# A change to a kernel

A Trainium2 kernel in raw Bass. Each change is traced through the code before it is run; then its result is given, and at the end why.

## The inputs

From the reference program:

~~~python
kernel_name = 'mk_macaron_d1_jaxref_r8_d56d55'
_drawn_inputs = setup_inputs
def setup_inputs(seed: int=0):
    np.random.seed(seed)
    _w = jnp.asarray
    def _L0_attn_setup():
        import jax, jax.numpy as jnp
        import numpy as np
        import math
        N_EMBD = 128
        N_HEAD = 16
        BLOCK_SIZE = 128
        B, T = (4, 128)
        key = jax.random.key(seed)
        ks = jax.random.split(key, 7)
        C = N_EMBD
        return {'x': jax.random.normal(ks[0], (B, T, C), dtype=jnp.float32), 'Wqk': jax.random.normal(ks[1], (C, 2 * C), dtype=jnp.float32) * 0.02, 'bqk': jnp.zeros((2 * C,), dtype=jnp.float32), 'Wgate': jax.random.normal(ks[2], (C, N_HEAD), dtype=jnp.float32) * 0.02, 'bgate': jnp.zeros((N_HEAD,), dtype=jnp.float32), 'Wproj': jax.random.normal(ks[3], (C, C), dtype=jnp.float32) * 0.02, 'bproj': jnp.zeros((C,), dtype=jnp.float32)}
    _L0_attn_in = _L0_attn_setup()
    def _L0_ffn_setup():
        import jax, jax.numpy as jnp
        import numpy as np
        B, T, D, E = (4, 128, 128, 8)
        HD = 4 * D
        key = jax.random.key(seed)
        k1, k2, k3, k4 = jax.random.split(key, 4)
        std = 0.5 * D ** (-0.5)
        bound = 3.0 ** 0.5 * std
        x = jax.random.normal(k1, (B, T, D), dtype=jnp.float32)
        router_w = jax.random.normal(k2, (E, D), dtype=jnp.float32) * 0.02
        expert_fc = jax.random.uniform(k3, (E, D, HD), dtype=jnp.float32, minval=-bound, maxval=bound)
        expert_proj = jax.random.normal(k4, (E, D, HD), dtype=jnp.float32) * 0.02
        return {'x': x, 'router_w': router_w, 'expert_fc': expert_fc, 'expert_proj': expert_proj}
    _L0_ffn_in = _L0_ffn_setup()
    _d = {'L0_attn_x': _L0_attn_in['x'], 'L0_attn_Wqk': _L0_attn_in['Wqk'], 'L0_attn_bqk': _L0_attn_in['bqk'], 'L0_attn_Wgate': _L0_attn_in['Wgate'], 'L0_attn_bgate': _L0_attn_in['bgate'], 'L0_attn_Wproj': _L0_attn_in['Wproj'], 'L0_attn_bproj': _L0_attn_in['bproj'], 'L0_ffn_router_w': _L0_ffn_in['router_w'], 'L0_ffn_expert_fc': _L0_ffn_in['expert_fc'], 'L0_ffn_expert_proj': _L0_ffn_in['expert_proj']}
    _x0 = _d['L0_attn_x']
    _d['L0_attn_x'] = jax.random.normal(jax.random.fold_in(jax.random.key(seed), 1), (8, 512, 128), dtype=_x0.dtype)
    del _x0
    return _d
def setup_inputs(seed=0):
    import zlib
    import numpy as np
    out = dict(_drawn_inputs(seed))
    spreads = {'L0_attn_bqk': (0.0, 0.8), 'L0_attn_bgate': (0.0, 0.8), 'L0_attn_bproj': (0.0, 0.1)}
    factors = {'L0_attn_Wqk': 8.0, 'L0_attn_Wgate': 8.0, 'L0_attn_Wproj': 8.0}
    for name, (base, spread) in spreads.items():
        noise = np.random.default_rng([zlib.crc32(name.encode()), seed]).standard_normal(out[name].shape)
        drawn = base * np.exp(spread * noise) if base else spread * noise
        out[name] = jnp.asarray(drawn.astype(out[name].dtype))
    for name, factor in factors.items():
        out[name] = (out[name] * factor).astype(out[name].dtype)
    return out
~~~

## The kernel

This version passes the check below. Parts that the changes do not touch are left out, as marked.

~~~python
import concourse.bass as bass
from concourse import mybir
from contextlib import ExitStack
B, T, C = 8, 512, 128
N_TILES = B * T // 128
N_HEADS, HEAD = 16, 8
WINDOWS = [max(4, 128 // 2 ** h) for h in range(N_HEADS)]
DENSE = 4
LIGHT = N_HEADS - DENSE
LC = LIGHT * HEAD
SHIFTS = 4
E, HID = 8, 512
KT = HID // 128
SEG = ((slice(0, 18), slice(18, N_TILES)), (slice(0, 20), slice(20, N_TILES)))
SEG_TILES = [[s.stop - s.start for s in segs] for segs in SEG]
MOST = max(max(n) for n in SEG_TILES) + 1
NB = 40
NBS = [[ns[0] + E, NB] for ns in SEG_TILES]
FULL = [ns[0] - (E - 1) for ns in SEG_TILES]
# ... lines 20 to 36 left out
ROW = 2 * C + 1
# ... lines 38 to 43 left out
BANK_COLS = [sum(128 + PREV[h] for h in (0, 1)), sum(128 + PREV[h] for h in (2, 3))]
# ... lines 45 to 47 left out
CONST = {"ident": 128, "below": 128, "first_of_ties": E, "block_no": max(max(n) for n in NBS), "full_blocks": MOST,
         "token": N_TILES, "head_scale": DENSE, "mask_first": DENSE * 128, "mask_rest": sum(BANK_COLS), "light_mask": LIGHT * 8}
# ... lines 50 to 53 left out
CONST_COLS = _at
SOON = CONST_AT["mask_first"][0]
def macaron(nc, x_in, w_qkg, b_qkg, w_q4, w_k4, b_q4, b_k4, w_proj, b_proj, w_router, w_fc, w_out, consts, out):
# ... lines 57 to 60 left out
    with ctx:
        def sb(name, shape, dt=f32):
            return ctx.enter_context(nc.sbuf_tensor(name, shape, dt))
        def sem(name):
            return ctx.enter_context(nc.semaphore(name))
        bank = [ctx.enter_context(nc.psum_tensor(f"bank{i}", [128, 512], f32)) for i in range(8)]
# ... lines 67 to 69 left out
        rows = sb("rows", [128, N_TILES, ROW])
        xn, x, token = rows[:, :, 0:C], rows[:, :, C:2 * C], rows[:, :, 2 * C]
        late = sb("late", [128, N_TILES * C + 2 * DENSE * 256])
        yg = late[:, 0:N_TILES * C].rearrange("p (n c) -> p n c", c=C)
        P = late[:, N_TILES * C:].rearrange("p (u s k) -> p u s k", u=2, k=128)
# ... lines 75 to 92 left out
        cst = sb("cst", [128, CONST_COLS])
        ones = sb("ones", [128, max(128, E * MOST)])
        identb = sb("identb", [128, 128], bf16)
        maskb = sb("maskb", [128, DENSE * 128 + sum(BANK_COLS)], bf16)
        def const(name):
            a, b = CONST_AT[name]
            return cst[:, a:b]
        ident = const("ident")
# ... lines 101 to 145 left out
        qkg = sb("qkg", [128, 2, 4, QKG])
        ks = sb("ks", [128, 2, SHIFTS, 4, LC])
        ks4 = sb("ks4", [128, 2, SHIFTS, 4, HEAD])
        prod = sb("prod", [128, SHIFTS, 4, LC])
        prod4 = sb("prod4", [128, SHIFTS, 4, HEAD])
        part = sb("part", [128, 4, LC, SHIFTS])
        part4 = sb("part4", [128, 4, HEAD, SHIFTS])
        sc = sb("sc", [128, 4, LIGHT, 8])
        scm = sb("scm", [128, 8 * 4 * LIGHT])
        pl = sb("pl", [128, 8 * 4 * LIGHT])
        pl4 = pl[:, :].rearrange("p (t h s) -> p t h s", s=8, t=4)
        osh = sb("osh", [128, 4, LC])
        nmax = sb("nmax", [128, 4, DENSE])
        PT = sb("PT", [128, 2, SLOTS, 128])
        v_side = sb("v_side", [128, 2, 3, (DENSE - 1) * HV])
        gl = sb("gl", [128, 4, N_HEADS])
        ge = sb("ge", [128, 2, 4, N_HEADS])
        gsum = sb("gsum", [128, 4])
        dg = sb("dg", [128, 4, N_HEADS])
        lmax, gmax, o4 = small["lmax"], small["gmax"], small["o4"]
        den = small["den"].rearrange("p (t h) -> p t h", t=4)
        rc = small["rc"].rearrange("p (t h) -> p t h", t=4)
        fac_l = small["fac_l"].rearrange("p (t h) -> p t h", t=4)
        fac_d = sb("fac_d", [128, 4, DENSE])
        gated = fcb[:, 0, :].rearrange("p (t c) -> p t c", t=4)
        gT = fcb[:, 1, :]
        rows_d = nc.dram_tensor("rows_d", [NB * 128, C], f32, kind="Internal")
        late_rows_d = nc.dram_tensor("late_rows_d", [NB * 128, ROW], f32, kind="Internal")
        y_d = nc.dram_tensor("y_d", [NB * 128, C], f32, kind="Internal")
        k_d = nc.dram_tensor("k_d", [PAD + B * T, LC], f32, kind="Internal")
        x_v = x_in.rearrange("b t c -> (b t) c").rearrange("(n p) c -> p n c", p=128)
        out_rows = out.rearrange("b t c -> (b t) c")
        x_in_s = [sem(f"x_loaded{n}") for n in range(len(X_IN))]
        const_s = sem("constants_loaded")
        late_const_s = sem("masks_loaded")
        route_w_s = sem("router_weights_loaded")
        ffn_w_s = sem("expert_weights_loaded")
        att_w_s = sem("attention_weights_loaded")
        cleared_s = sem("buffers_cleared")
        ones_s = sem("side_ones_set")
        zero_s = sem("dram_padding_zeroed")
        no_row_s = sem("row_without_token_ready")
        no_token_s = sem("rows_without_token_stored")
        xid_s = [sem(f"late_rows_loaded{n}") for n in range(5)]
        masks_s = sem("masks_cast")
        step_s = sem("vector_step")
        xres_s = sem("residual_updated")
        mean_s = sem("means_ready")
        cent_s = sem("rows_centred")
        sq_s = sem("squares_ready")
        var_s = sem("squares_summed")
        rstd_s = sem("spread_known")
        eps_s = sem("variance_ready")
        root_s = sem("inverse_root_ready")
        norm_s = sem("rows_normalised")
        rt_px_s = sem("route_rows_transposed")
        rt_T_s = sem("route_transposes_copied")
        logit_s = sem("logits_ready")
        read_s = sem("logits_read")
        hot_s = sem("expert_choice_ready")
        so_far_s = sem("running_counts_ready")
        centring_s = sem("centring_matrices_ready")
        wc_px_s = sem("router_weights_centred")
        wrc_s = sem("router_weights_copied")
# ... lines 210 to 215 stand in the diff
        st_s = [sem(f"block_stored{n}") for n in range(2)]
        px_s = sem("pair_transposed")
        xT_s = sem("pair_transpose_copied")
        h_s = sem("hidden_ready")
        r_s = sem("relu_ready")
        hT_s = sem("hidden_squared")
        py_s = sem("block_output_ready")
        y_s = sem("block_output_copied")
        bias_s = sem("output_bias_added")
        bq_s = sem("query_bias_scaled")
        xb_s = sem("batch_normalised")
        a_px_s = sem("batch_transposed")
        a_xT_s = sem("batch_transpose_copied")
        q_s = sem("dense_queries_ready")
        k_s = sem("dense_keys_ready")
        qkT_s = sem("dense_qk_copied")
        qkg_p_s = sem("qkg_ready")
        qkg_s = sem("qkg_biased")
        kw_s = sem("keys_written")
        ks_s = [sem(f"shifted_keys_loaded{n}") for n in range(2)]
        v_side_s = [sem(f"side_values_loaded{n}") for n in range(2)]
        s_s = sem("dense_scores_ready")
        nmax_s = sem("dense_max_ready")
        p_s = sem("dense_probs_ready")
        pt_s = sem("dense_probs_transposed")
        ptc_s = sem("dense_probs_copied")
        pv_s = sem("dense_outputs_ready")
        lprod_s = sem("light_products_ready")
        lsc_s = sem("light_scores_ready")
        lp_s = sem("light_probs_ready")
        lpart_s = sem("light_parts_ready")
        gl_s = sem("gate_logits_ready")
        ge_s = sem("gates_ready")
        gated_s = sem("gated_ready")
        gp_s = sem("gated_transposed")
        gT_s = sem("gated_copied")
        proj_s = sem("projection_ready")
# ... lines 253 to 261 stand in the diff
            return a[:, 0:E * k].rearrange("p (e t) -> p e t", e=E)
        def batch(i):
            return slice(4 * i, 4 * i + 4)
        def squares_for(n):
            return early_sq if n < len(LN1) else sq
        def len_of(tiles):
            return tiles.stop - tiles.start
        def runs(lo, hi, alone):
            cuts = sorted({lo, hi, *(c for a in alone for c in (a, a + 1) if lo <= c <= hi)})
            return list(zip(cuts, cuts[1:]))
        def ahead(i, n, k):
            i, n = i + (n + k) // UNITS, (n + k) % UNITS
            return (i, n) if i < B else None
        def unit(n):
            if n == 0:
                return 0, [(h, h * 128, 128) for h in range(DENSE)]
            t, k = (n + 1) // 2, (n - 1) % 2
            return t, [(h, SCORE_AT[h][1], 128 + PREV[h]) for h in (2 * k, 2 * k + 1)]
        def slots(n):
            return range(1, DENSE + 1) if n == 0 else range(3) if n % 2 else range(3, SLOTS)
        block = ctx.enter_context(nc.Block())
        def normalise_batch(eng, i):
            eng.wait_ge(root_s, len(SEG[0]) + [4 * i < tiles.stop for tiles in LN2].index(True))
            if i:
                eng.wait_ge(a_px_s, i)
            eng.tensor_tensor(xb[:, :, :], xn[:, ds(i * 4, 4), :],
                              rstd[:, ds(i * 4, 4)].unsqueeze(2).to_broadcast([128, 4, C]), ALU.mult).then_inc(xb_s, 1)
        def light_products(eng, i, u):
            lq = qkg[:, u, :, LQ:LQ + LC]
            eng.wait_ge(ks_s[u], (i // 2 + 1) * 32 * SHIFTS)
            if i:
                eng.wait_ge(lsc_s, i)
            eng.tensor_tensor(prod4[:, :, :, :], ks4[:, u, :, :, :],
                              lq[:, :, 0:HEAD].unsqueeze(1).to_broadcast([128, SHIFTS, 4, HEAD]), ALU.mult)
            for s in range(SHIFTS):
                ins = eng.tensor_tensor(prod[:, s, :, :], ks[:, u, s, :, :], lq, ALU.mult)
            ins.then_inc(lprod_s, 1)
        def light_parts(eng, i, u):
            eng.wait_ge(lp_s, i + 1)
            eng.tensor_tensor(part4[:, :, :, :].rearrange("p t d s -> p s t d"), ks4[:, u, :, :, :],
                              pl4[:, :, 0, 0:SHIFTS].rearrange("p t s -> p s t").unsqueeze(3).to_broadcast(
                                  [128, SHIFTS, 4, HEAD]), ALU.mult)
            for s in range(SHIFTS):
                ins = eng.tensor_tensor(part[:, :, :, s].rearrange("p t (h d) -> p (t h) d", d=HEAD),
                                        ks[:, u, s, :, :].rearrange("p t (h d) -> p (t h) d", d=HEAD),
                                        pl4[:, :, :, SHIFTS + s].rearrange("p t h -> p (t h)").unsqueeze(2).to_broadcast(
                                            [128, 4 * LIGHT, HEAD]), ALU.mult)
            ins.then_inc(lpart_s, 1)
        def normalise(eng, f, r, tiles):
            eng.wait_ge(*r)
            for t in range(tiles.start, tiles.stop):
                ins = eng.tensor_scalar(xn[:, t, :], x[:, t, :], rowsum[:, t:t + 1], rstd[:, t:t + 1], ALU.add, ALU.mult)
            ins.then_inc(norm_s, 1)
        @block.sync
        def _(sp):
            for n, tiles in enumerate(X_IN):
                sp.dma_start(x[:, tiles, :], x_v[:, tiles, :]).then_inc(x_in_s[n], 16)
            sp.dma_start(cst[:, SOON:], consts[:, SOON:]).then_inc(late_const_s, 16)
            sp.wait_ge(cleared_s, 9)
            for k in range(2):
                sp.dma_start(rows_d[k * NP * 128:(k + 1) * NP * 128, :].rearrange("(p n) c -> p n c", p=128),
                             yg[:, 0:NP, :]).then_inc(zero_s, 16)
            sp.dma_start(k_d[0:PAD, :], yg[0:PAD, 0, 0:LC]).then_inc(zero_s, 16)
            sp.dma_start(fc[:, :, :], w_fc.rearrange("e d h -> d e h")).then_inc(ffn_w_s, 16)
            sp.dma_start(wo[:, :, :, :].rearrange("p e k d -> p (e k) d"),
                         w_out.rearrange("e (k p) d -> p (e k) d", p=128)).then_inc(ffn_w_s, 16)
            for dst, src in ((wqkg, w_qkg), (bqkg, b_qkg.to_broadcast([128, QKG - DENSE]))):
                sp.dma_start(dst[:, 0:DK], src[:, 0:DK]).then_inc(att_w_s, 16)
                sp.dma_start(dst[:, DK:LK].rearrange("p (h d) -> p h d", d=HV)[:, :, 0:HEAD],
                             src[:, LC:LC + DENSE * HEAD].rearrange("p (h d) -> p h d", d=HEAD)).then_inc(att_w_s, 16)
                sp.dma_start(dst[:, LK:QKG], src[:, LC + DENSE * HEAD:QKG - DENSE]).then_inc(att_w_s, 16)
            for dst, src in ((wq4, w_q4), (wk4, w_k4), (bq4, b_q4), (bk4, b_k4), (wproj, w_proj)):
                sp.dma_start(dst[:, :], src).then_inc(att_w_s, 16)
            sp.dma_start(bproj[:, :], b_proj.to_broadcast([128, C])).then_inc(att_w_s, 16)
            def load(f, j):
                src = late_rows_d[ds(j * 256, 256), 0:C] if f else rows_d[ds(j * 256, 256), :]
                sp.dma_start(xs[:, :, :], src.rearrange("(u p) c -> p u c", p=128)).then_inc(ld_s, 16)
            def load_late(f, k):
                if f:
                    a, b = LATE[k]
                    sp.dma_start(xid[:, a:b, :], late_rows_d[a * 128:b * 128, C:].rearrange("(n p) c -> p n c", p=128)
                                 ).then_inc(xid_s[k], 16)
            def store(f, j, v):
                if f:
                    return
                sp.wait_ge(y_s, 2 * j + v + 1)
                sp.dma_start(y_d[ds(j * 256 + v * 128, 128), :], ys[:, v, :]).then_inc(st_s[v], 16)
            def ffn(f):
                def step(j, first=False, last=False):
                    if not first:
                        store(f, j - 1, 1)
                    if not last:
# ... lines 354 to 359 stand in the diff
                sp.wait_ge(px_s, NP * f + 1)
                load(f, 1)
                load_late(f, 1)
                step(0, first=True)
                near = CROSS[f] - 2
                with sp.Fori(1, near) as j:
                    step(j)
                sp.wait_ge(scat_s[1], 16 * placed(f, 1))
                for k in range(3):
                    step(near + k)
                    load_late(f, 2 + k)
                with sp.Fori(near + 3, NP - 2) as j:
                    step(j)
                step(NP - 2, last=True)
                step(NP - 1, last=True)
                store(f, NP - 1, 1)
            def keys(i, u):
                sp.wait_ge(qkg_s, 2 * i + 2)
                sp.dma_start(k_d[ds(i * T + PAD, T), :].rearrange("(t p) c -> p t c", p=128),
                             qkg[:, u, :, LK:LK + LC]).then_inc(kw_s, 16)
                sp.wait_ge(kw_s, i * 16 + 16)
                for s in range(SHIFTS):
                    sp.dma_start(ks[:, u, s, :, :],
                                 k_d[ds(i * T + (PAD + s + 1 - SHIFTS), T), :].rearrange("(t p) c -> p t c", p=128)
                                 ).then_inc(ks_s[u], 16)
                for s in range(SHIFTS):
                    sp.dma_start(ks4[:, u, s, :, :],
                                 k_d[ds(i * T + (PAD + s + 1 - 2 * SHIFTS), T), 0:HEAD].rearrange(
                                     "(t p) c -> p t c", p=128)).then_inc(ks_s[u], 16)
                for h in range(1, DENSE):
                    sp.dma_start(v_side[SIDE[h]:SIDE[h] + PREV[h], u, :, (h - 1) * HV:(h - 1) * HV + HEAD],
                                 qkg[128 - PREV[h]:128, u, 0:3, DK + h * HV:DK + h * HV + HEAD]
                                 ).then_inc(v_side_s[u], 16)
            ffn(0)
            sp.wait_ge(zero_s, 48)
            sp.wait_ge(no_row_s, 1)
            for i in range(B):
                keys(i, i % 2)
                a, b = i * FILL, min((i + 1) * FILL, NB)
                if a < b:
                    sp.dma_start(late_rows_d[a * 128:b * 128, :].rearrange("(p n) c -> p n c", p=128),
                                 no_token.unsqueeze(1).to_broadcast([128, b - a, ROW])).then_inc(no_token_s, 16)
            ffn(1)
            sp.wait_ge(out_s, 16 * NB)
        @block.gpsimd
        def _(pool):
            pool.memset(ones[:, :], 1.0).then_inc(cleared_s, 1)
            pool.memset(minus_half[:, :], -0.5).then_inc(cleared_s, 1)
            for f in range(2):
                pool.memset(same[f][:, :, :], 1.0).then_inc(cleared_s, 1)
            pool.wait_ge(cleared_s, 4)
            for f in range(2):
                for h in range(2):
                    pool.memset(by_expert(same[f][:, h, :], SEG_TILES[f][h])[:, :, 0], 0.0).then_inc(cleared_s, 1)
            pool.memset(yg[:, 0:NP, :], 0.0).then_inc(cleared_s, 1)
            pool.memset(P[:, :, :, :], 0.0).then_inc(cleared_s, 1)
            pool.memset(v_side[:, :, :, :], 0.0).then_inc(cleared_s, 1)
            pool.memset(sc[:, :, :, :], -BIG).then_inc(cleared_s, 1)
            for w, last in ((wqkg, 0.0), (bqkg, 1.0)):
                pool.memset(w[:, DK:LK].rearrange("p (h d) -> p h d", d=HV)[:, :, HEAD:HV], last).then_inc(cleared_s, 1)
            pool.wait_ge(cleared_s, 14)
            for h in range(1, DENSE):
                if h > 1:
                    pool.wait_ge(ones_s, h - 1)
                pool.memset(v_side[SIDE[h]:SIDE[h] + PREV[h], :, :, h * HV - 1:h * HV], 1.0).then_inc(ones_s, 1)
            pool.wait_ge(ones_s, DENSE - 1)
            def scatter(f, h, tiles, steps):
                pool.wait_ge(norm_s, steps)
                pool.wait_ge(slot_s, 2 * f + h + 1)
                for t in range(tiles.start, tiles.stop):
# ... lines 430 to 436 stand in the diff
                    pool.indirect_dma_start(
                        out=out_rows, out_offset=bass.IndirectOffsetOnAxis(ap=xid[:, b, C:C + 1].bitcast(u32), axis=0),
                        in_=xid[:, b, 0:C], in_offset=None, bounds_check=B * T - 1, oob_is_err=False).then_inc(out_s, 16)
            def gather(h, lo, hi):
                for v in range(2):
                    pool.wait_ge(st_s[v], 16 * (NBS[0][h] // 2))
                for t in range(lo, hi):
                    pool.indirect_dma_start(
                        out=yg[:, t, :], out_offset=None, in_=y_d[0:NBS[0][h] * 128, :],
                        in_offset=bass.IndirectOffsetOnAxis(ap=slot[:, t:t + 1].bitcast(u32), axis=0)
                    ).then_inc(gath_s[t // 4], 16)
            def squares(n, tiles):
                pool.wait_ge(cent_s, n + 1)
                pool.wait_ge(var_s, n)
                pool.tensor_tensor(sq[:, 0:len_of(tiles), :], xn[:, tiles, :], xn[:, tiles, :], ALU.mult).then_inc(sq_s, 1)
            def centre(tiles):
                pool.wait_ge(mean_s, 1)
                pool.tensor_tensor(xn[:, tiles, :], x[:, tiles, :],
                                   rowsum[:, tiles].unsqueeze(2).to_broadcast([128, len_of(tiles), C]), ALU.add
                                   ).then_inc(cent_s, 1)
            def add_output_bias(i):
                pool.wait_ge(att_w_s, 16 * 12)
                pool.wait_ge(cent_s, len(LN1) + 1 + [4 * i < tiles.stop for tiles in LN2].index(True))
                pool.tensor_tensor(x[:, batch(i), :], x[:, batch(i), :],
                                   bproj[:, :].unsqueeze(1).to_broadcast([128, 4, C]), ALU.add).then_inc(bias_s, 1)
            def roots(k, tiles):
                pool.wait_ge(eps_s, k)
                pool.tensor_tensor(rstd[:, tiles], var[:, tiles], minus_half[:, 0:len_of(tiles)], ALU.pow).then_inc(root_s, 1)
            def window(i):
                if i > 0:
                    light_products(pool, i, i % 2)
                if i in (0, 2):
                    roots(3 + i // 2, LN2[1 + i // 2])
                if i + 2 < B:
                    normalise_batch(pool, i + 2)
                if i == 1:
                    centre(LN2[2])
                    squares(6, LN2[2])
                if 3 <= i:
                    roots(2 + i, batch(i - 3))
                    normalise(pool, 1, (root_s, 2 + i), batch(i - 3))
                add_output_bias(i)
                if i + 1 < B:
                    light_parts(pool, i, i % 2)
            roots(1, SEG[0][0])
            pool.wait_ge(zero_s, 48)
            for k in range(3):
                scatter(0, 0, slice(6 * k, 6 * k + 6), k + 1)
            scatter(0, 1, SEG[0][1], 4)
            gather(0, 0, 14)
            roots(2, LN2[0])
            normalise_batch(pool, 0)
            gather(0, 14, SEG[0][0].stop)
            gather(1, SEG[0][1].start, N_TILES)
            for i in range(B):
                window(i)
            pool.wait_ge(no_token_s, 16 * -(-NB // FILL))
            scatter(1, 0, slice(0, 16), 8)
            scatter(1, 0, batch(4), 9)
            for i in range(5, B):
                roots(i + 5, batch(i))
                normalise(pool, 1, (root_s, i + 5), batch(i))
            scatter(1, 1, SEG[1][1], 12)
            put_out(range(NB))
        @block.scalar
        def _(act):
            act.dma_start(cst[:, 0:SOON], consts[:, 0:SOON]).then_inc(const_s, 16)
            act.dma_start(wr[:, :], w_router).then_inc(route_w_s, 16)
            act.preload_act_table(ACT.Exp)
            def normalise_rows(r, t0, t1):
                act.wait_ge(*r)
                for t in range(t0, t1):
                    ins = act.activation(xn[:, t, :], xn[:, t, :], ACT.Copy, scale=rstd[:, t:t + 1])
                ins.then_inc(norm_s, 1)
            def squares(n, tiles, at=0):
# ... lines 512 to 514 left out
                act.activation(squares_for(n)[:, at:at + len_of(tiles), :], xn[:, tiles, :], ACT.Square).then_inc(sq_s, 1)
# ... lines 516 to 596 left out
            def dense_probs(i, n):
# ... lines 598 to 601 left out
                rows = P[:, t % 2, :, :].rearrange("p s k -> p (s k)")
                for h, a0, w in heads:
                    s, to = bank[(n + i) % 2], 128 * (P_SLOT[h + 1] + 1)
                    if 1 < h and 128 < w:
                        side = 128 * P_SLOT[SLOTS - 1] + SIDE[h]
                        act.activation(rows[:, side:side + w - 128], s[:, a0:a0 + w - 128], ACT.Exp, bias=nmax[:, t, h:h + 1])
                        a0, w = a0 + w - 128, 128
                    act.activation(rows[:, to - w:to], s[:, a0:a0 + w], ACT.Exp, bias=nmax[:, t, h:h + 1]).then_inc(p_s, 1)
# ... lines 610 to 663 left out
            act.wait_ge(late_const_s, 16)
            act.activation(identb[:, :], ident, ACT.Copy).then_inc(masks_s, 1)
            a, b_ = CONST_AT["mask_first"][0], CONST_AT["mask_rest"][1]
            act.activation(maskb[:, :], cst[:, a:b_], ACT.Copy).then_inc(masks_s, 1)
# ... lines 668 to 670 left out
            ffn(0, {SEG_TILES[0][0] // 2 - 2: [lambda: act.wait_ge(expert_s, 2)]}, late_work=[lambda: squares(4, LN2[0])])
# ... lines 672 to 686 left out
            ffn(1, {
                    SEG_TILES[1][0] // 2 - 2: [lambda: act.wait_ge(expert_s, 4)]},
                before=[lambda: route_copy_batch(B - 1, 7), lambda: square_sums(14, batch(B - 1))])
        @block.vector
        def _(dve):
# ... lines 692 to 702 left out
            def centre(tiles, more=False):
                ins = nc.vector.scalar_tensor_tensor(xn[:, tiles, :], over_c(rowsum, tiles), -1.0 / C,
# ... lines 705 to 735 left out
            def find_best(f, h, b):
                k = SEG_TILES[f][h]
# ... lines 738 to 743 left out
            def choose_first(f, h):
                k = SEG_TILES[f][h]
# ... lines 746 to 759 left out
            def count_blocks(f, h, b):
                k = SEG_TILES[f][h]
# ... lines 762 to 783 left out
            def place_first(f, h, b):
                k = SEG_TILES[f][h]
# ... lines 786 to 790 left out
            def place_rest(f, h):
                k = SEG_TILES[f][h]
# ... lines 793 to 800 left out
            def place_blocks(f, h):
                a, b = (0, SEG_TILES[f][0]) if h == 0 else (SEG_TILES[f][0], NB)
# ... lines 803 to 985 left out
            nc.vector.tensor_scalar(centring, ident, -1.0 / C, None, ALU.add).then_inc(centring_s, 1)
# ... lines 987 to 1029 left out
            dve.wait_ge(late_const_s, 16)
            dve.wait_ge(cleared_s, 14)
            add_bias(0, 0)
            normalise_batch(nc.vector, 1)
            add_bias(0, 1)
            gate_logits(0)
            dense_max(0, 0)
            dense_max(0, 1)
            for i in range(B):
                for n in range(UNITS):
                    slot_of(i, n)
            gate(B - 1)
            half_attended(B - 1)
            row_sums(batch(B - 2))
            means(batch(B - 2))
            scaled_variance(12, batch(B - 3))
            attended(B - 1)
            half_attended(B)
            row_sums(batch(B - 1))
            means(batch(B - 1))
            scaled_variance(13, batch(B - 2))
            choose(1, 1, 4)
            scaled_variance(14, batch(B - 1))
            count_blocks(1, 1, 2)
            bases(1, 1)
            place_tokens(1, 1, 2)
            def late_loaded(k):
                return lambda: dve.wait_ge(xid_s[k], 16)
            ffn(1, {0: ([late_loaded(0)], ()), 1: ((), [lambda: place_blocks(1, 1)]),
                    **{LATE[k][0] // 2: ([late_loaded(k)], ()) for k in range(1, len(LATE))}})
        @block.tensor
        def _(pe):
            def route_turn(g, banks):
                pe.wait_ge(x_in_s[[RG * g < tiles.stop for tiles in X_IN].index(True)], 16)
                if g > 1:
                    pe.wait_ge(rt_T_s, g - 1)
                for k in range(RG):
                    mm = pe.transpose(bank[banks[g % 2]][:, k * 128:(k + 1) * 128], x[:, RG * g + k, :], ident)
                mm.then_inc(rt_px_s, 1)
            def route_logits(g, b):
                tiles = SEG[0][RG * g >= SEG[0][1].start]
                pe.wait_ge(rt_T_s, g + 1)
                for k in range(RG):
                    at = 512 - (tiles.stop - RG * g - k) * E
                    mm = pe.matmul(bank[b][:, at:at + E], rT[:, g % 2, k * 128:(k + 1) * 128], wrc[:, :], start=True, stop=True)
                mm.then_inc(logit_s, 1)
            def route_turn_batch(q, b):
                pe.wait_ge(att_s, q + 1)
                for t in range(4):
                    mm = pe.transpose(bank[b][:, t * 128:(t + 1) * 128], x[:, 4 * q + t, :], ident)
                mm.then_inc(rt_px_s, 1)
            def route_logits_batch(q):
                tiles = SEG[1][4 * q >= SEG[1][1].start]
                pe.wait_ge(rt_T_s, GROUPS + q + 1)
                for t in range(4):
                    at = 512 - (tiles.stop - 4 * q - t) * E
                    mm = pe.matmul(bank[4][:, at:at + E], rT[:, t // 2, t % 2 * 128:(t % 2 + 1) * 128], wrc[:, :],
                                   start=True, stop=True)
                mm.then_inc(logit_s, 1)
            def rank(f, h, b):
                pe.wait_ge(hot_s, 2 * f + h + 1)
                cols = SEG_TILES[f][h] * E
                k = SEG_TILES[f][h]
                pe.matmul(bank[b][:, 0:cols], rest[:, :], hot[:, 0:cols], start=True, stop=False)
                pe.wait_ge(so_far_s, 2 * f + h + 1)
# ... lines 1095 to 1100 stand in the diff
                    mm = pe.transpose(bank[5][:, v * 128:(v + 1) * 128], xs[:, v, :], ident)
                mm.then_inc(px_s, 1)
            def first_products(f, j, v, first=False):
                if v == 0 or first:
                    pe.wait_ge(xT_s, 2 * j + (2 * NP * f + v + 1))
                for k in range(KT):
                    mm = pe.matmul(bank[v][:, k * 128:(k + 1) * 128], fcb[:, v, k * 128:(k + 1) * 128], xT[:, v, :],
                                   start=True, stop=True)
                mm.then_inc(h_s, 1)
            def second_products(f, j, v):
                e = pe.value_load(expert[0:1, ds(2 * j + v, 1)], min_val=0, max_val=E - 1)
                pe.wait_ge(hT_s, 2 * j + (2 * NP * f + v + 1))
                for k in range(KT):
                    mm = pe.matmul(bank[OUT_BANK[f] + v][:, 0:128], hT[:, v, k, :], wo[:, ds(e, 1), k, :],
                                   start=(k == 0), stop=(k == KT - 1))
                mm.then_inc(py_s, 1)
            def ffn_step(f, j, first=False, last=False):
                first_products(f, j, 0)
                if first:
                    pe.wait_ge(xT_s, 2 * NP * f + 2)
                else:
                    second_products(f, j - 1, 1)
                if not last:
                    turn_rows(f, j + 1)
                first_products(f, j, 1, first)
                second_products(f, j, 0)
            def ffn(f, work):
                pe.wait_ge(ffn_w_s, 32)
                turn_rows(f, 0)
                ffn_step(f, 0, first=True)
                for lo, hi in runs(1, NP - 1, work):
                    for w in work.get(lo, ()):
                        w()
                    if hi > lo + 1:
                        with pe.Fori(lo, hi) as j:
                            ffn_step(f, j)
                    else:
                        ffn_step(f, lo)
                for w in work.get(NP - 1, ()):
                    w()
                ffn_step(f, NP - 1, last=True)
                second_products(f, NP - 1, 1)
            def turn_batch(i):
                pe.wait_ge(xb_s, i + 1)
                if i >= 3:
                    pe.wait_ge(gT_s, i - 2)
                for t in range(4):
                    mm = pe.transpose(bank[6][:, t * 128:(t + 1) * 128], xb[:, t, :], ident)
                mm.then_inc(a_px_s, 1)
            def dense_queries(i):
                pe.wait_ge(a_xT_s, i + 1)
                if i >= 3:
                    pe.wait_ge(rt_T_s, GROUPS + i - 2)
                pe.matmul(bank[7][:, :], wq4[:, :], xnT[:, i % 2, :], start=True, stop=True).then_inc(q_s, 1)
            def dense_keys(i):
                pe.matmul(bank[6][:, :], wk4[:, :], xnT[:, i % 2, :], start=True, stop=True).then_inc(k_s, 1)
            def project_tiles(i, k):
                if 2 * i + k:
                    pe.wait_ge(qkg_s, 2 * i + k)
                for v in range(2):
                    t = 2 * k + v
                    mm = pe.matmul(bank[5][:, v * QKG:(v + 1) * QKG], xnT[:, i % 2, t * 128:(t + 1) * 128], wqkg[:, :],
                                   start=True, stop=True)
                mm.then_inc(qkg_p_s, 1)
# ... lines 1165 to 1179 left out
            def turn_probs(i, n):
# ... lines 1181 to 1183 left out
                for c, k in enumerate(slots(n)):
                    mm = pe.transpose(bank[3][:, c * 128:(c + 1) * 128], P[:, (n + 1) // 2 % 2, P_SLOT[k], :], ident)
# ... lines 1186 to 1200 left out
                    pe.matmul(o(1, DENSE), PT[:, t % 2, SLOTS - 1, :], v_side[:, u, t - 1, :], start=True, stop=False)
                for h in range(1, DENSE):
                    mm = pe.matmul(o(h, h + 1), PT[:, t % 2, h + 1, :], v(t, h), start=(t == 0), stop=(t == 0 or h == DENSE - 1))
                mm.then_inc(pv_s, 1)
            def turn_gated(i):
                pe.wait_ge(gated_s, i + 1)
                pe.wait_ge(qkT_s, (DENSE + 1) * min(i + 3, B))
                if i == B - 2:
                    pe.wait_ge(slot_s, 3)
                for t in range(4):
                    mm = pe.transpose(bank[6][:, t * 128:(t + 1) * 128], gated[:, t, :], ident)
                mm.then_inc(gp_s, 1)
            def project(i):
                pe.wait_ge(gT_s, i + 1)
                for t in range(4):
                    mm = pe.matmul(bank[7][:, t * 128:(t + 1) * 128], gT[:, t * 128:(t + 1) * 128], wproj[:, :],
                                   start=True, stop=True)
                mm.then_inc(proj_s, 1)
            def slot_of(i, n):
                nxt = ahead(i, n, 2)
                if nxt:
                    scores(*nxt)
                if n == 0 and i:
                    outputs(i - 1, 3)
                if n == 5:
                    if i == 6:
                        pe.wait_ge(read_s, 3)
                    outputs(i, 2)
                turn_probs(i, n)
                if i + 1 < B:
                    if n == 0:
                        turn_batch(i + 1)
                    if n == 1:
                        dense_queries(i + 1)
                        project_tiles(i + 1, 0)
                    if n == 2:
                        dense_keys(i + 1)
                    if n == 3:
                        project_tiles(i + 1, 1)
                if i:
                    if n == 4:
                        turn_gated(i - 1)
                    if n == 5:
                        project(i - 1)
                if n in (2, 3):
                    outputs(i, n - 2)
                if i >= 2 and n == 0:
                    route_turn_batch(i - 2, 7)
                if i >= 2 and n == (3 if i == 6 else 4):
                    route_logits_batch(i - 2)
                if (i, n) == (6, 5):
                    rank(1, 0, 6)
            pe.wait_ge(const_s, 16)
            pe.wait_ge(route_w_s, 16)
            pe.wait_ge(centring_s, 1)
            pe.matmul(bank[2][:, 0:E], centring, wr[:, :], start=True, stop=True).then_inc(wc_px_s, 1)
            route_turn(0, (6, 7))
            pe.wait_ge(wrc_s, 1)
            pe.wait_ge(cleared_s, 8)
            for g in range(GROUPS):
                if g + 1 < GROUPS:
                    route_turn(g + 1, (6, 7))
                route_logits(g, 4 if RG * g < SEG[0][0].stop else 3)
                if g == 10:
# ... lines 1265 to 1270 stand in the diff
            pe.wait_ge(masks_s, 2)
            pe.wait_ge(ones_s, DENSE - 1)
            turn_batch(0)
            dense_queries(0)
            dense_keys(0)
            for k in range(2):
                project_tiles(0, k)
            scores(0, 0)
            scores(0, 1)
            pe.wait_ge(y_s, 2 * NP)
            for i in range(B):
# ... lines 1282 to 1287 stand in the diff
            route_turn_batch(B - 2, 3)
# ... lines 1289 to 1295 stand in the diff
    import concourse.bacc as bacc
    from concourse import mybir as mb
    from concourse.bass_utils import run_bass_kernel_spmd as run
    a = {k.split("_", 1)[1]: np.ascontiguousarray(v) for k, v in inputs.items()}
    wqk, bqk = a["attn_Wqk"], a["attn_bqk"]
    def spread_heads(w):
        z = np.zeros((w.shape[0], 32 - HEAD), w.dtype)
        return np.concatenate([p for h in range(DENSE) for p in (w[:, h * HEAD:(h + 1) * HEAD], z)], axis=1)
    p = np.arange(128)
    key = np.arange(-128, 128)
    lag = p[:, None] - key[None, :]
    off = [np.where((lag >= 0) & (lag < w), 0.0, -BIG) for w in WINDOWS[:DENSE]]
    o = np.arange(7, -1, -1)
    light = np.where(p[:, None, None] < o[None, :, None], -BIG, np.zeros((128, 8, LIGHT)))
    consts = {
        "ident": np.eye(128), "below": np.triu(np.ones((128, 128)), 1),
        "mask_first": np.concatenate([m[:, 128:] for m in off], axis=1),
        "mask_rest": np.concatenate([m[:, 128 - v:] for m, v in zip(off, PREV)], axis=1),
        "light_mask": light.reshape(128, -1),
        "first_of_ties": np.tile(np.arange(E, 0, -1), (128, 1)),
        "block_no": np.tile(np.arange(max(max(n) for n in NBS)), (128, 1)),
        "full_blocks": np.tile(128 * np.arange(MOST), (128, 1)),
        "token": p[:, None] + 128 * np.arange(N_TILES)[None, :],
        "head_scale": SCALE * (p[:, None] // 32 == np.arange(DENSE)[None, :]),
    }
    consts = np.concatenate([consts[n] for n in CONST], axis=1).astype(np.float32)
    no_bias = np.zeros(HEAD, bqk.dtype)
    b_q4 = np.concatenate([spread_heads(np.concatenate([bqk[h * HEAD:(h + 1) * HEAD] if g == h else no_bias
                                                        for g in range(DENSE)])[None, :]).reshape(128, 1)
                           for h in range(DENSE)], axis=1)
    arrays = {
        "x": a["attn_x"],
        "w_qkg": np.concatenate([wqk[:, DENSE * HEAD:], a["attn_Wgate"]], axis=1),
        "b_qkg": np.concatenate([bqk[DENSE * HEAD:], a["attn_bgate"]])[None, :],
        "w_q4": spread_heads(wqk[:, :C]), "w_k4": spread_heads(wqk[:, C:]),
        "b_q4": b_q4, "b_k4": spread_heads(bqk[None, C:]).reshape(128, 1),
        "w_proj": a["attn_Wproj"], "b_proj": a["attn_bproj"][None, :],
        "w_router": a["ffn_router_w"].T, "w_fc": a["ffn_expert_fc"],
        "w_out": a["ffn_expert_proj"].transpose(0, 2, 1), "consts": consts,
    }
    arrays = {k: np.ascontiguousarray(v) for k, v in arrays.items()}
    nc = bacc.Bacc("TRN2", target_bir_lowering=False, num_devices=1)
    args = [nc.dram_tensor(f"in_{n}", v.shape, mb.dt.from_np(v.dtype), kind="ExternalInput").ap() for n, v in arrays.items()]
    out = nc.dram_tensor("out_rows", (B, T, C), mb.dt.float32, kind="ExternalOutput").ap()
    macaron(nc, *args, out)
    r = run(nc, [{f"in_{n}": v for n, v in arrays.items()}], core_ids=[0])
    return r.results[0]["out_rows"]
~~~

## The check

Each version is built for the chip and then run in the instruction-level simulator with its race detector on. The run must end, and the outputs must be finite and agree with the reference within bounds. A version can fail by a data race, a semaphore race, a deadlock, NaN or inf, wrong values, a read of memory that it has not written, or a refusal by the build. The simulator fills memory that was never written with NaN and refuses most reads of bytes that still belong to an earlier tile.

## Change 1, to the kernel above

~~~diff
--- before.py
+++ after.py
@@ -210,6 +210,7 @@
         rank_s = sem("ranks_ready")
         slot_s = sem("slots_ready")
         expert_s = sem("block_experts_ready")
+        first_scat_s = sem("first_rows_scattered")
         scat_s = [sem(f"rows_scattered{n}") for n in range(2)]
         gath_s = [sem(f"outputs_gathered{n}") for n in range(B)]
         ld_s = sem("pair_loaded")
@@ -253,9 +254,10 @@
         att_s = sem("attention_added")
         out_s = sem("output_stored")
         FILL = 8
+        FIRST = 15
         LATE = ((0, 8), (8, 2 * CROSS[1]), (2 * CROSS[1], 20), (20, 30), (30, NB))
         def placed(f, h):
-            return sum(SEG_TILES[g][h] for g in range(f + 1))
+            return sum(SEG_TILES[g][h] for g in range(f + 1)) - (0 if h else FIRST)
         def probs_after(i, n):
             return 16 * i + 4 + 2 * n
         def by_expert(a, k):
@@ -354,6 +356,7 @@
                         sp.wait_ge(px_s, j + (NP * f + 2))
                         load(f, j + 2)
                     store(f, j, 0)
+                sp.wait_ge(first_scat_s, 16 * FIRST)
                 sp.wait_ge(scat_s[0], 16 * placed(f, 0))
                 load(f, 0)
                 load_late(f, 0)
@@ -430,7 +433,8 @@
                     pool.indirect_dma_start(
                         out=(late_rows_d if f else rows_d)[:, :],
                         out_offset=bass.IndirectOffsetOnAxis(ap=slot[:, t:t + 1].bitcast(u32), axis=0),
-                        in_=rows[:, t, :] if f else xn[:, t, :], in_offset=None).then_inc(scat_s[h], 16)
+                        in_=rows[:, t, :] if f else xn[:, t, :], in_offset=None
+                    ).then_inc(first_scat_s if f == 0 and t < FIRST else scat_s[h], 16)
             def put_out(blocks):
                 for b in blocks:
                     pool.wait_ge(y_s, 2 * NP + b + 1)
@@ -1095,6 +1099,9 @@
                 pe.matmul(bank[b][:, 0:cols], ones[:, 0:128], so_far[:, 0:cols], start=False, stop=True)
                 pe.matmul(bank[b][:, cols:cols + E], ones[:, 0:128], by_expert(so_far, k)[:, :, k - 1],
                           start=True, stop=True).then_inc(rank_s, 1)
+            def keep_busy(n):
+                for k in range(n):
+                    pe.matmul(bank[0][:, :], ident, cst[:, 0:512], start=True, stop=True)
             def turn_rows(f, j):
                 pe.wait_ge(ld_s, (j + (NP * f + 1)) * 16)
                 for v in range(2):
@@ -1265,6 +1272,9 @@
                     pe.wait_ge(centring_s, 2)
                     rank(0, 0, 4)
             rank(0, 1, 3)
+            pe.wait_ge(late_const_s, 16)
+            pe.wait_ge(first_scat_s, 16 * FIRST)
+            keep_busy(5)
             ffn(0, {})
             pe.wait_ge(att_w_s, 16 * 12)
             pe.wait_ge(cleared_s, 14)
@@ -1282,6 +1292,7 @@
                 for n in range(UNITS):
                     slot_of(i, n)
             outputs(B - 1, 3)
+            keep_busy(3)
             turn_gated(B - 1)
             project(B - 1)
             pe.wait_ge(ptc_s, UNITS * B)
@@ -1289,7 +1300,9 @@
             route_logits_batch(B - 2)
             route_turn_batch(B - 1, 7)
             route_logits_batch(B - 1)
+            keep_busy(1)
             rank(1, 1, 2)
+            keep_busy(1)
             ffn(1, {})
 def kernel(**inputs):
     import numpy as np
~~~

### Trace

**Step 1. Inventory.**
- Hunk 1 adds the semaphore `first_scat_s`.
- Hunk 2 adds `FIRST = 15` and lowers `placed(f, 0)` by 15.
- Hunk 3 makes the sync queue wait for `first_scat_s` at 240 in each `ffn(f)`.
- Hunk 4 sends the increments of scatters with `f == 0 and t < FIRST` to `first_scat_s` instead of `scat_s[h]`.
- Hunk 5 defines `keep_busy(n)`: n fp32 matmuls of `ident` by `cst[:, 0:512]` into all of `bank[0]`.
- Hunk 6 puts waits on `late_const_s` and `first_scat_s`, then `keep_busy(5)`, before the tensor engine's `ffn(0, {})`.
- Hunk 7 puts `keep_busy(3)` after `outputs(B - 1, 3)`.
- Hunk 8 puts `keep_busy(1)` on both sides of `rank(1, 1, 2)`.

**Step 2. Do the split counts still add up?** `SEG_TILES` is [[18, 14], [20, 12]]. In phase 0, segment 0, the calls cover t = 0..5, 6..11 and 12..17. Tiles 0..14 give `first_scat_s` 15·16 = 240, and tiles 15, 16, 17 give `scat_s[0]` 48. `placed(0, 0)` = 18 − 15 = 3, so the sync wait is for 48. The last call splits at t = 15 inside its loop, which the per-tile condition handles. In phase 0, segment 1, t = 18..31 is never below 15, so `scat_s[1]` reaches 224, and `placed(0, 1)` = 14 asks for 224. In phase 1, t = 0..14 has `f == 1`, so all 20 tiles go to `scat_s[0]`: 48 + 320 = 368. `placed(1, 0)` = 38 − 15 = 23 asks for 368. `placed(1, 1)` = 26 is unchanged. Every total matches.

**Step 3. Can another set of increments meet a wait?** The Trainium skill's DMA page says that completions of different DMAs are not ordered and that only the full count means landed. Each of these waits asks for the sum of every increment issued up to that phase: 240 of 240, 48 of 48, 368 of 368. Phase 1 adds to `scat_s[0]` only after `pool.wait_ge(no_token_s, ...)`, and those stores are issued by the sync queue after its own `ffn(0)`, therefore after its wait for 48. No later increment can help the early wait. In `ffn(1)` the wait for 240 is already met and harmless.

**Step 4. Does the load still see all rows?** `load(0, 0)` now follows both `sp.wait_ge(first_scat_s, 16 * FIRST)` and `sp.wait_ge(scat_s[0], 16 * placed(f, 0))`, hence all 18 scatters. Later reuse of `xn` and `slot` follows gathers, which follow `st_s`, the stores, and those loads, so that chain still covers the moved tiles. A use of `placed` or `scat_s` in left-out lines cannot be judged; none is printed outside the sync and GpSimd code.

**Step 5. Can the tensor engine's new wait close a cycle?** `pe.wait_ge(first_scat_s, 240)` follows both `rank(0, 0, 4)` and `rank(0, 1, 3)`. The scatters need `norm_s` at 3, `slot_s` at 1 and `zero_s` at 48. `slot_s` follows from the first rank, already issued; `zero_s` comes from sync DMAs that need only `cleared_s` at 9. The next tensor instructions, `turn_rows(0, 0)`, wait for `ld_s`, which needs all 18 scatters. The new wait is therefore a weaker condition on the same path. `late_const_s` is raised by the sync queue's DMA after the x loads, with no wait in front. No cycle arises.

**Step 6. Is the moving operand written when read?** The constant widths are 128 + 128 + 8 + 40 + 21 + 32 + 4 = 361 (`block_no` is max(26, 40, 28, 40) = 40; `MOST` = 21). So `SOON` = 361, and columns 361..511 are the first 151 of `mask_first`'s 512. Columns 0..360 come from the scalar queue's DMA, for which the engine has passed `pe.wait_ge(const_s, 16)`; the rest come from the sync DMA closed by the added `pe.wait_ge(late_const_s, 16)`. Without that wait, uninitialised bytes would be read. Values are finite, `-BIG` included, and multiplication by the identity keeps them so. Whether a left-out line rewrites those columns of `cst` cannot be seen; the printed ones only read it.

**Step 7. Is the matmul legal?** `ident` is [128, 128] fp32, the moving operand is [128, 512] fp32, the output is 512 fp32 columns, exactly one 2 KiB bank. That is within the limits of the Trainium skill's PSUM page. `start=True, stop=True` makes each a complete group.

**Step 8. Who else is in bank 0 before `ffn(0)`?** Printed tensor writes so far go to bank 2 (centred weights), 6 and 7 (transposes), 4 and 3 (logits, ranks). No printed reader touches bank 0. Then `first_products(0, 0, 0)` overwrites it on the same engine; the PSUM page says matmuls complete in program order and PSUM writes land in issue order. `start=True` there clears any flags, so the filler sums do not leak into the hidden values.

**Step 9. Is bank 0 still being read at `keep_busy(3)`?** This is the sharpest question. `unit` gives seven units, and scores use `bank[(n + i) % 2]`. For i = 7, unit 5 is in bank 0 (12 % 2) and unit 6 in bank 1. The bank 0 readers left are the vector maximum of unit 5 and the scalar `Exp` of unit 5. `slot_of(7, 6)` runs `turn_probs(7, 6)`, which transposes `P` for unit 6. Its waiting lines are left out, but reading that `P` requires `p_s` at `probs_after(7, 6)` = 112 + 4 + 12 = 128, the total of all increments. The scalar queue is strict FIFO, and its unit 5 activations, side ones included, precede unit 6's increment. The maximum precedes the `Exp`, which takes it as bias through `nmax`. `outputs(B - 1, 3)` stands in between as well. Its output bank is not printed.

**Step 10. `keep_busy(1)` twice near the end.** After the previous filler, printed writes use banks 6, 7, 3, 4 and 2; nothing reads bank 0. `rank(1, 1, 2)` has its own bank, and its open group is finished by `stop=True`. The last filler precedes `ffn(1)`, whose first write to bank 0 is `first_products(1, 0, 0)` on the same engine; the vector reader there waits for `h_s`, which the filler does not raise. All later counts are unaffected.

**Step 11. Weighing.** Counts split exactly, the new waits sit on an existing path, and the filler results are never read. The riskiest new access is the `keep_busy(3)` write to bank 0, closed by the unit 6 probabilities that `turn_probs(7, 6)` must have, which come after unit 5's reads on a FIFO engine. The remaining doubt lies in left-out lines that might reuse `cst` or bank 0. The forecast is a pass.

Verdict before the run: it passes the check (chance of passing: 90 in 100).

### Result

The version passed the check. It also gave the right result on a Trainium2 chip.

## Why change 1 passed

A near version failed with a semaphore race:

~~~text
SemaphoreRace: PE (I-3544) waits for semaphore $142 rows_scattered0 >= 240, which can be met by Pool (I-409) (incremented it to 16), Pool (I-412) (incremented it to 32), Pool (I-415) (incremented it to 48), Pool (I-418) (incremented it to 64), Pool (I-421) (incremented it to 80), Pool (I-424) (incremented it to 96), Pool (I-429) (incremented it to 112), Pool (I-432) (incremented it to 128), Pool (I-435) (incremented it to 144), Pool (I-438) (incremented it to 160), Pool (I-441) (incremented it to 176), Pool (I-444) (incremented it to 192), Pool (I-449) (incremented it to 208), Pool (I-452) (incremented it to 224), Pool (I-455) (incremented it to 240) and also by Pool (I-418) (incremented it  [cut]
~~~

From that version to this one:

~~~diff
--- before.py
+++ after.py
@@ -211,4 +211,5 @@
         slot_s = sem("slots_ready")
         expert_s = sem("block_experts_ready")
+        first_scat_s = sem("first_rows_scattered")
         scat_s = [sem(f"rows_scattered{n}") for n in range(2)]
         gath_s = [sem(f"outputs_gathered{n}") for n in range(B)]
@@ -254,7 +255,8 @@
         out_s = sem("output_stored")
         FILL = 8
+        FIRST = 15
         LATE = ((0, 8), (8, 2 * CROSS[1]), (2 * CROSS[1], 20), (20, 30), (30, NB))
         def placed(f, h):
-            return sum(SEG_TILES[g][h] for g in range(f + 1))
+            return sum(SEG_TILES[g][h] for g in range(f + 1)) - (0 if h else FIRST)
         def probs_after(i, n):
             return 16 * i + 4 + 2 * n
@@ -355,4 +357,5 @@
                         load(f, j + 2)
                     store(f, j, 0)
+                sp.wait_ge(first_scat_s, 16 * FIRST)
                 sp.wait_ge(scat_s[0], 16 * placed(f, 0))
                 load(f, 0)
@@ -431,5 +434,6 @@
                         out=(late_rows_d if f else rows_d)[:, :],
                         out_offset=bass.IndirectOffsetOnAxis(ap=slot[:, t:t + 1].bitcast(u32), axis=0),
-                        in_=rows[:, t, :] if f else xn[:, t, :], in_offset=None).then_inc(scat_s[h], 16)
+                        in_=rows[:, t, :] if f else xn[:, t, :], in_offset=None
+                    ).then_inc(first_scat_s if f == 0 and t < FIRST else scat_s[h], 16)
             def put_out(blocks):
                 for b in blocks:
@@ -1270,5 +1274,5 @@
             rank(0, 1, 3)
             pe.wait_ge(late_const_s, 16)
-            pe.wait_ge(scat_s[0], 16 * 15)
+            pe.wait_ge(first_scat_s, 16 * FIRST)
             keep_busy(5)
             ffn(0, {})
~~~

The easiest place to break is the tensor engine's new wait for the first 15 scatters. Segment 0 of the first phase issues 18 scatters, 16 each, so 288 in all, and the Trainium skill's DMA page says that nothing orders DMAs across the 16 engines.

The near version had `pe.wait_ge(scat_s[0], 16 * 15)`. Its message says `rows_scattered0 >= 240` can be met by one set of increments, I-409 through I-455, "and also by" another set whose printed part begins at I-418. That second set is cut off. It is likely one that swaps early scatters for the last three, because 15 of 18 suffice.

Here `first_scat_s if f == 0 and t < FIRST else scat_s[h]` gives the waited semaphore exactly 15 increments, so 240 needs them all. The other counts were moved to match. `placed(0, 0)` is 3, so the sync queue waits for 48, and `placed(1, 0)` is 23, so it waits for 368 = 48 + 320. The added `sp.wait_ge(first_scat_s, 16 * FIRST)` keeps `load(0, 0)` behind all 18 scatters. The message faults a wait that an uncounted increment can also meet, one ordered neither after the wait nor after the increments that the wait counts.

Columns 361 to 511 of the filler's operand are closed by `pe.wait_ge(late_const_s, 16)`, and the columns before them by `pe.wait_ge(const_s, 16)`. Nothing printed reads its result from `bank[0]`.

The trace in hindsight. Steps 2 and 3 decided it: every wait on the split semaphores asks for all the increments issued up to that phase, which is the property that the near version's tensor engine wait lacked.

Step 9 errs in "unit 5 activations, side ones included". Unit 5 holds heads 0 and 1, and a side activation needs `1 < h`, so it has none. The bank argument does not depend on this; 12 % 2 = 0 and 112 + 4 + 12 = 128 recount correctly. Step 6 overstates in "uninitialised bytes would be read": leaving out that wait need not mean that the read comes before the load.

Step 9 also rested on left-out wait lines in `turn_probs`, and the output bank of `outputs` is not printed. Steps 4 and 6 left open unseen uses of `scat_s` and `cst`. The passing simulator run shows that none of these faulted in this check. The right result on the chip is a separate observation.

To carry over. When a wait is added for the first part of a group of DMAs, check that every increment of that semaphore that it does not count is ordered after the wait or after the increments that it counts. If the part gets its own semaphore, recount every later total on the old one.
